# A change to a kernel

A Trainium2 kernel in Tile. Each change is traced through the code before it is run; then its result is given, and at the end why.

## The inputs

From the reference program:

~~~python
kernel_name = 'mk_adj_preln_d4_adj_256_4adb9f'
~~~

The reference program's inputs, by name, type and shape:

~~~text
x: float32 [128, 64, 256]
adj: float32 [64, 64]
L0_gnn_W1: float32 [512, 256]
L0_gnn_b1: float32 [512]
L0_gnn_g1: float32 [512]
L0_gnn_be1: float32 [512]
L0_gnn_W2: float32 [256, 512]
L0_gnn_b2: float32 [256]
L0_gnn_g2: float32 [256]
L0_gnn_be2: float32 [256]
L1_gnn_W1: float32 [256, 128]
L1_gnn_b1: float32 [128]
L1_gnn_W2: float32 [128, 256]
L1_gnn_b2: float32 [256]
L2_gnn_Wg0: float32 [256, 256]
L2_gnn_bg0: float32 [256]
L2_gnn_Wg1: float32 [256, 256]
L2_gnn_bg1: float32 [256]
L2_gnn_Wih: float32 [4, 1024, 256]
L2_gnn_Whh: float32 [4, 1024, 256]
L2_gnn_bih: float32 [4, 1024]
L2_gnn_bhh: float32 [4, 1024]
L3_gnn_W_lin: float32 [256, 256]
L3_gnn_W_val: float32 [256, 256]
L3_gnn_a: float32 [4, 64]
L3_gnn_W_out: float32 [256, 256]
L3_gnn_src: int32 [512]
L3_gnn_dst: int32 [512]
~~~

## The kernel

This version passes the check below. Parts that the changes do not touch are left out, as marked.

~~~python
from contextlib import ExitStack
import concourse.bass as bass
import concourse.tile as tile
from concourse import mybir
from concourse.masks import make_identity
from concourse._compat import with_exitstack
F32 = mybir.dt.float32
I32 = mybir.dt.int32
AF = mybir.ActivationFunctionType
ALU = mybir.AluOpType
AX = mybir.AxisListType
PSUM = bass.MemoryType.PSUM
# ... lines 13 to 18 left out
class Ops:
# ... lines 20 to 22 left out
    def tt(self, o, a, b, op):
        self.v.tensor_tensor(o, a, b, op=op)
    def add(self, o, a, b):
        self.tt(o, a, b, ALU.add)
    def sub(self, o, a, b):
        self.tt(o, a, b, ALU.subtract)
    def mul(self, o, a, b):
        self.tt(o, a, b, ALU.mult)
    def ts(self, o, a, s1, op0, s2=None, op1=None):
        if op1 is None:
            self.v.tensor_scalar(o, a, s1, None, op0=op0)
        else:
            self.v.tensor_scalar(o, a, s1, s2, op0=op0, op1=op1)
    def stt(self, o, a, s, b, op0, op1, acc=None):
        if acc is None:
            self.v.scalar_tensor_tensor(o, a, s, b, op0=op0, op1=op1)
        else:
            self.v.scalar_tensor_tensor(o, a, s, b, op0=op0, op1=op1, accum_out=acc)
# ... lines 41 to 46 left out
    def copy(self, o, a):
        self.v.tensor_copy(o, a)
    def recip(self, o, a):
        self.v.reciprocal(o, a)
def halve(sq):
    return dict(s1=0.0, op0=ALU.is_ge, s2=0.5, op1=ALU.subtract)
class Eig:
# ... lines 54 to 57 left out
        self.ps = ctx.enter_context(tc.tile_pool(name="eigps", bufs=2, space=PSUM))
        self.tiles = {}
    def t(self, name, *shape, dt=F32):
        key = (name, shape)
        if key not in self.tiles:
            n = "e_" + name + "_" + "_".join(map(str, shape))
            self.tiles[key] = self.pool.tile([64, *shape], dt, name=n)
        return self.tiles[key]
    def psum(self, n):
        return self.ps.tile([64, n], F32, name="eps")
# ... lines 68 to 96 left out
        self.J = t("J", 64)
        nc.gpsimd.iota(self.J[:], pattern=[[1, 64]], base=0, channel_multiplier=0,
                       allow_small_or_imprecise_dtypes=True)
        self.P = t("P", 1)
# ... lines 101 to 114 left out
        self.R = t("R", 1)
# ... lines 116 to 127 left out
    def tridiagonal(self, S):
        o, nc, t = self.o, self.nc, self.t
        ident = self.k.ident[:64, :64]
        AQ = t("AQ", 128)
        A, QT = AQ[:, 0:64], AQ[:, 64:128]
        o.copy(A, S)
        o.copy(QT, ident)
        E = t("E", 64)
# ... lines 136 to 138 left out
        ssq, h, q, b, nz, den, kap, uc, pu, hk, nwc, nuc, nku = (
            t("h_" + x, 1) for x in "ssq h q b nz den kap uc pu hk nwc nuc nku".split())
        nc.vector.memset(u[:], 0.0)
        for i in range(62):
# ... lines 143 to 146 left out
            rest = u[:, i + 2:64]
# ... lines 148 to 162 left out
            R = self.mm(uc[:].to_broadcast([64, 64]), AQ[:])
# ... lines 164 to 177 left out
        D = t("D", 64)
        self.row_of(D[:], dc[:])
        return D, E, QT
    def split(self, D, E):
# ... lines 182 to 250 left out
        NB, kq, bq = t("NB", 4), t("kq", 4), t("bq", 4)
# ... lines 252 to 313 left out
    def sweep(self):
        o, nc, t = self.o, self.nc, self.t
        L = self.leaf
# ... lines 317 to 400 left out
        C, S = s16("C"), s16("S")
# ... lines 402 to 405 left out
        sm1, df2, tb, tb2, q2, rt1, rt2, cs, k, qt, cond, rn, c1, sn, swap = (
            s1("b_" + s) for s in "sm df tb tb2 q rt1 rt2 cs k qt cond rn c1 sn swap".split())
# ... lines 408 to 413 left out
        o.ts(q2[:], sm1[:], **halve(0))
# ... lines 415 to 422 left out
        o.ts(q[:], df2[:], **halve(0))
        o.stt(cs[:], q[:], rt, df2[:], ALU.mult, ALU.add)
        o.ts(qt[:], tb[:], **halve(0))
        o.ts(x[:], cs[:], cs[:], ALU.mult)
        o.tt(cond[:], x[:], tb2[:], ALU.is_gt)
# ... lines 428 to 435 left out
        o.tt(swap[:], q2[:], q[:], ALU.is_equal)
# ... lines 437 to 442 left out
        o.cp(S[:], OM[:], sn[:].to_broadcast([64, 16]))
        o.cp(C[:], OM[:], c1[:].to_broadcast([64, 16]))
# ... lines 445 to 453 left out
        o.cp(d, OM[:], rt1[:].to_broadcast([64, 16]))
        o.cp(d[:, 1:16], OM[:, 0:15], rt2[:].to_broadcast([64, 15]))
# ... lines 456 to 458 left out
        o.cp(e, OL[:], x[:].to_broadcast([64, 16]))
# ... lines 460 to 469 left out
    def leaves(self, DE, n):
# ... lines 471 to 474 left out
        left, li = t("left", 1), t("lefti", 1, dt=I32)
        o.ts(left[:], self.leaf["l"][:], 64.0, ALU.is_lt)
        p = self.mm(self.ones[:], left[:])
# ... lines 478 to 488 left out
        o.ts(oh[:], self.J[:, 0:16], self.R[:], ALU.is_equal)
# ... lines 490 to 497 left out
    def merge(self, QT, lam, w, rho, N):
        o, nc, t = self.o, self.nc, self.t
        ident = self.k.ident[:64, :64]
        J = self.J
# ... lines 502 to 504 left out
        DR, lt, eq, P = s64("DR"), s64("lt"), s64("eq"), s64("P")
        self.row_of(DR[:], lam[:])
        o.ts(lt[:], DR[:], lam[:], ALU.is_lt)
        o.stt(eq[:], DR[:], lam[:], self.below[:], ALU.is_equal, ALU.mult)
# ... lines 509 to 513 left out
        o.ts(P[:], J[:], rank[:], ALU.is_equal)
        X = t("X", N, 4)
        for f, lhsT in ((0, QT[:]), (1, lam[:].to_broadcast([64, 64]))):
# ... lines 517 to 526 left out
        o.copy(X[:, :, 3], J[:, 0:N])
        az, NS, RM, DEF = (t("m_" + x, N) for x in "az NS RM DEF".split())
# ... lines 529 to 533 left out
        o.tt(tol[:], tol[:], x[:], ALU.max)
        o.ts(tol[:], tol[:], 8.0 * EPS, ALU.mult)
        o.ts(az[:], az[:], rho, ALU.mult)
        o.ts(NS[:], az[:], tol[:], ALU.is_gt)
# ... lines 538 to 540 left out
        CUR, NP, NN = t("CUR", 4), t("NP", 3), t("NN", 3)
        h, dt, tz, rot, u, c, s, c2, s2, a = (s1("d_" + x) for x in "h dt tz rot u c s c2 s2 a".split())
        MK = t("m_MK", N)
        nc.vector.memset(CUR[:], 0.0)
        nc.vector.memset(NP[:], 0.0)
        o.cp(CUR[:], NS[:, 0:1].to_broadcast([64, 4]), X[:, 0, :])
        for j in range(1, N):
            qc, dc, zc = (CUR[:, i:i + 1] for i in range(3))
            qn, dn, zn = (X[:, j, i:i + 1] for i in range(3))
            o.ts(h[:], zc, zc, ALU.mult, TINY, ALU.max)
            o.stt(h[:], zn, zn, h[:], ALU.mult, ALU.add)
            o.sub(dt[:], dn, dc)
            o.stt(tz[:], zn, zc, dt[:], ALU.mult, ALU.mult)
# ... lines 554 to 559 left out
            o.ts(s[:], zc, u[:], ALU.mult, 2.0, ALU.mult)
            o.ts(a[:], qn, s[:], ALU.mult)
            o.stt(NP[:, 0:1], qc, c[:], a[:], ALU.mult, ALU.subtract)
# ... lines 563 to 571 left out
            o.cp(X[:, j, 0:3], rot[:].to_broadcast([64, 3]), NN[:])
            o.ts(MK[:], J[:, 0:N], CUR[:, 3:4], ALU.is_equal, rot[:], ALU.mult)
            o.cp(X[:, :, 0:3], MK[:, :, None].to_broadcast([64, N, 3]), NP[:, None, :].to_broadcast([64, N, 3]))
            o.tt(DEF[:], DEF[:], MK[:], ALU.max)
            o.cp(CUR[:], NS[:, j:j + 1].to_broadcast([64, 4]), X[:, j, :])
        wide, R3 = t("m_wide", 3, 64), t("m_R3", 3, 64)
        self.widen(wide[:, 0, :], X[:, :, 1], N)
        self.widen(wide[:, 1, :], X[:, :, 2], N)
        self.widen(wide[:, 2, :], DEF[:], N)
        p = self.mm(self.FIRST[N][:].to_broadcast([64, 64]), wide[:].rearrange("p a b -> p (a b)"))
# ... lines 582 to 597 left out
        dn, last, gap, hi, rz, f, right, sg, org = (s1("s_" + x) for x in "dn last gap hi rz f right sg org".split())
# ... lines 599 to 601 left out
        o.ts(last[:], dn[:], FAR / 2, ALU.is_gt)
# ... lines 603 to 608 left out
        def secular(out, delta, at):
            o.ts(xx[:], delta, at, ALU.subtract)
# ... lines 611 to 613 left out
        o.ts(de[:], Dm[:], dcol[:], ALU.subtract)
# ... lines 615 to 617 left out
        o.stt(right[:], f[:], 0.0, nl[:], ALU.is_lt, ALU.mult)
        o.ts(sg[:], right[:], -2.0, ALU.mult, 1.0, ALU.add)
        o.copy(org[:], dcol[:])
        o.cp(org[:], right[:], dn[:])
        o.ts(de[:], Dm[:], org[:], ALU.subtract)
# ... lines 623 to 625 left out
        for b in range(30, -1, -1):
# ... lines 627 to 629 left out
            o.mul(st[:], st[:], sg[:])
            secular(f[:], de[:], st[:])
            o.ts(f[:], f[:], sg[:], ALU.mult, 0.0, ALU.is_lt)
# ... lines 633 to 635 left out
        o.mul(st[:], st[:], sg[:])
        o.ts(de[:], de[:], st[:], ALU.subtract)
# ... lines 638 to 641 left out
        num, off, V = s64("num"), s64("off"), s64("V")
# ... lines 643 to 645 left out
        o.ts(off[:], off[:], 0.0, ALU.is_gt)
        nc.vector.memset(xx[:], 1.0)
        o.ts(rr[:], D, dcol[:], ALU.subtract, -1.0, ALU.mult)
# ... lines 649 to 659 left out
        o.ts(x[:], zcol[:], **halve(0))
# ... lines 661 to 676 left out
    def vectors(self, S, U, UT):
        o, t = self.o, self.t
        D, E, QhT = self.tridiagonal(S)
        DE, n, PT, WS, rho = self.split(D, E)
        QT, lam = self.leaves(DE, n)
        self.merge(QT, lam, WS[:, 0:1], rho[:, 0:1], 32)
        QsT, V = self.merge(QT, lam, WS[:, 1:2], rho[:, 1:2], 64)
# ... lines 684 to 689 left out
R = 65
# ... lines 691 to 723 left out
class Plan:
# ... lines 725 to 768 left out
    def rest(self):
# ... lines 770 to 777 left out
class Fast:
    def __init__(self, tc, ctx, k):
        self.tc, self.nc, self.k = tc, k.nc, k
        self.o = Ops(k.nc)
        self.pool = ctx.enter_context(tc.tile_pool(name="fast", bufs=1))
        self.rows = ctx.enter_context(tc.tile_pool(name="fastr", bufs=2))
        self.ps = ctx.enter_context(tc.tile_pool(name="fastps", bufs=2, space=PSUM))
        self.psv = ctx.enter_context(tc.tile_pool(name="fastvps", bufs=1, space=PSUM))
        self.tiles = {}
    def t(self, name, p, *shape, dt=F32):
        if name not in self.tiles:
            self.tiles[name] = self.pool.tile([p, *shape], dt, name="f_" + name)
        return self.tiles[name]
    def mm(self, *terms, p=64, n=64):
        ps = self.ps.tile([p, n], F32, name="fps")
# ... lines 793 to 795 left out
    def act(self, out, a, f, **kw):
        return self.nc.scalar.activation(out, a, f, **kw)
    def sum(self, out, a, s, b, op0, op1=ALU.mult, name="junk"):
        n, w = a.shape[0], a.shape[-1]
        self.o.stt(self.t(name, 128, 64)[:n, 0:w], a, s, b, op0, op1, acc=out)
    def constants(self):
        o, nc, k, t = self.o, self.nc, self.k, self.t
        iota = lambda x, pat, base, m: nc.gpsimd.iota(x, pattern=pat, base=base, channel_multiplier=m,
                                                      allow_small_or_imprecise_dtypes=True)
        ident = k.ident
        self.J = t("J", 128, 64)
        iota(self.J[:], [[1, 64]], 0, 0)
# ... lines 808 to 816 stand in the diff
        self.JR = t("JR", 64, 64)
        o.copy(self.JR[:], ident[:64, 63::-1])
        self.I2 = t("I2", 64, 128)
        o.copy(self.I2[:, 0:64], ident[:64, :64])
        o.copy(self.I2[:, 64:128], ident[:64, :64])
        self.q, self.uw, self.ME = t("q", 128, 18, 4, 2), t("uw", 128, 4, 2), t("ME", 128, 2, 64)
        for x, v in ((self.q[:, 0, :, 0], 0.0), (self.q[:, 0, :, 1], 1.0), (self.q[:, 1, :, 0], 1.0),
# ... lines 824 to 832 left out
        o.ts(self.low[:], self.J[:64, :], self.P, ALU.is_lt)
# ... lines 834 to 842 left out
        iota(X[0:64, :], [[1, 64]], 1, 64)
        iota(X[64:128, :], [[1, 64]], 1, 64)
        o.ts(X[:], X[:], self.dl, ALU.mult, -2.0, ALU.add)
        self.HN = t("HN", 128, 64)
        o.ts(self.HN[:], self.J[:], -0.5, ALU.add, self.h, ALU.mult)
    def tridiagonal(self, S, made, plan):
        o, nc, t = self.o, self.nc, self.t
# ... lines 850 to 942 stand in the diff
        ident = self.k.ident[:64, :64]
        V, VT = t("V", 64, 64), t("VT", 64, 64)
        p = self.ps.tile([64, 64], F32, name="fps")
        nc.tensor.transpose(p[:], V[:], ident)
        self.act(VT[:], p[:], AF.Copy)
        kc = t("kc", 64, 1)
        self.sum(kc[:], self.KAPs, 1.0, ident, ALU.mult)
        N, NT, B = t("N0", 64, 64), t("NT0", 64, 64), t("B0", 64, 64)
        o.stt(N[:], self.mm((VT[:], VT[:]))[:], kc[:], self.low[:], ALU.mult, ALU.mult)
        p = self.ps.tile([64, 64], F32, name="fps")
        nc.tensor.transpose(p[:], N[:], ident)
        self.act(NT[:], p[:], AF.Copy)
        self.act(B[:], V[:], AF.Copy, scale=kc[:])
        for k in range(6):
            p = self.mm((NT[:], B[:]))
            B2 = t(f"B{(k + 1) % 3}", 64, 64)
            o.tt(B2[:], B[:], p[:], ALU.add if k else ALU.subtract)
            B = B2
            if k < 5:
                N2, NT2 = t(f"N{(k + 1) % 3}", 64, 64), t(f"NT{(k + 1) % 3}", 64, 64)
                self.act(N2[:], self.mm((NT[:], N[:]))[:], AF.Copy)
                self.act(NT2[:], self.mm((N[:], NT[:]))[:], AF.Copy)
                N, NT = N2, NT2
        self.GT = t("GT", 64, 64)
# ... lines 967 to 977 stand in the diff
        o.copy(NE[:], NB[:])
        o.ts(NE[:, 0:1], pe[:, 0:1], -1.0, ALU.mult)
        pd = self.mm((self.k.ones[:64, 0:64], DM[:]))
        D = t("D", 64, 64)
        o.copy(D[:], pd[:])
        ae, rr, ex = t("ae", 64, 64), t("rr", 64, 64), t("ex", 64, 64)
        o.mabs(ae[:], NE[:])
        o.copy(rr[:], ae[:])
        o.add(rr[:, 1:64], ae[:, 1:64], ae[:, 0:63])
        lo, hi, w, sc, mid = (t("c_" + s, 64, 1) for s in "lo hi w sc mid".split())
        o.sub(ex[:], D[:], rr[:])
        o.red(lo[:], ex[:], ALU.min)
        o.add(ex[:], D[:], rr[:])
        o.red(hi[:], ex[:], ALU.max)
# ... lines 992 to 997 left out
        o.mabs(ex[:], D[:])
        o.tt(ex[:], ex[:], ae[:], ALU.max)
        o.red(nrm[:], ex[:], ALU.max)
        o.mul(nrm[:], nrm[:], sc[:])
        Q = t("Q", 64, 2, 64)
        o.ts(Q[:, 0, :], D[:], mid[:], ALU.subtract, sc[:], ALU.mult)
# ... lines 1004 to 1013 left out
    def poly(self, X, each):
        o, nc, t = self.o, self.nc, self.t
        PB = t("PB", 128, 33, 64)
        W = t("W", 128, 64)
        o.ts(PB[:, 1, :], X, self.DD[:, 0:1], ALU.subtract)
        for s in range(1, 32):
            o.stt(W[:], X, self.DD[:, s:s + 1], PB[:, s, :], ALU.subtract, ALU.mult)
# ... lines 1021 to 1028 left out
    def values(self):
# ... lines 1030 to 1033 left out
        def signs(s):
            if s % 4 == 3:
                SG = self.SG = self.rows.tile([128, 4, 64], F32, name="f_SG", bufs=3)
# ... lines 1037 to 1041 left out
        sg = t("tws", 64, 3, 64)
        for i, y in enumerate((det[:], PB[0:64, 32, :], pb[:, 0:64])):
            self.act(sg[:, i, :], y, AF.Sign)
        o.mul(sg[:, 0, :], sg[:, 0, :], sg[:, 1, :])
        o.mul(sg[:, 0, :], sg[:, 0, :], sg[:, 2, :])
        for last, y in enumerate((sg[:, 0, :], self.SG[0:64, 3, :])):
# ... lines 1048 to 1053 left out
        o.stt(OH[:], self.TR[:], NN[:, 0:1], CM[:], ALU.is_lt, ALU.subtract)
        p = self.ps.tile([64, 65], F32, name="fps")
        nc.tensor.matmul(p[:, 0:64], OH[:], NN[:, 0:64], start=True, stop=True)
        nc.tensor.matmul(p[:, 64:65], CM[:], NN[:, 64:65], start=True, stop=True)
        c, L = t("v_c", 64, 1), t("v_L", 64, 1)
        self.sum(c[:], p[:, 0:64], self.TC[:], self.one[:], ALU.is_gt)
        o.add(c[:], c[:], p[:, 64:65])
        o.ts(L[:], c[:], self.dl, ALU.mult, -2.0, ALU.add)
        X1 = self.X0
        p = self.mm((self.I2[:], L[:]), p=128, n=1)
# ... lines 1064 to 1067 left out
        cf, c1, f0, f1, lam = (t("v_" + x, 64, 1) for x in "cf c1 f0 f1 lam".split())
        self.cf = cf
        self.sum(cf[:], F[:], 0.0, self.one[:], ALU.is_gt)
        o.ts(c1[:], cf[:], -1.0, ALU.add)
        J = self.J[:64, :]
        self.sum(f1[:], J, cf[:], F[:], ALU.is_equal, name="jk")
        self.sum(f0[:], J, c1[:], F[:], ALU.is_equal)
# ... lines 1075 to 1078 left out
        o.add(lam[:], L[:], c1[:])
        o.ts(lam[:], lam[:], -2.0, ALU.max, 2.0, ALU.min)
        self.lam = lam
    def twisted(self):
        o, nc, t = self.o, self.nc, self.t
        J = self.J[:64, :]
        nl = t("nl", 128, 1)
        o.copy(nl[:], self.mm((self.I2[:], self.lam[:]), p=128, n=1)[:])
        ME, M = self.ME, self.ME[:, 0, :]
        o.ts(M, self.DD[:], nl[:], ALU.subtract)
        q, qt = self.q, t("qt", 128, 2, 4, 2)
        rows = ME[:].rearrange("p t (c s) -> p t c s", c=4)
        for s in range(16):
            o.mul(qt[:], rows[:, :, :, s, None].to_broadcast([128, 2, 4, 2]), q[:, s + 1::-1, :, :][:, 0:2])
# ... lines 1093 to 1095 left out
        for c in (1, 2):
            o.mul(ut[:], q[:, 17:15:-1, c, :], uw[:, c, None, :].to_broadcast([128, 2, 2]))
# ... lines 1098 to 1102 left out
        o.mul(pt, q[:, 1:17].rearrange("p s c v -> p c v s"), uw[:, :, :, None].to_broadcast([128, 4, 2, 16]))
# ... lines 1104 to 1108 left out
        DR = t("DR", 128, 2, 64)
        D, R = DR[:, 0, :], DR[:, 1, :]
        o.mul(D, pc[:, 1:65], pr)
        o.mul(R[:, 0:63], pc[:, 0:63], pr[:, 1:64])
        pb = self.mm((self.k.ident[64:128, 64:128], DR[64:128].rearrange("p a b -> p (a b)")), n=128)
        g, RF, RB, OHr, z1, z = (t("w_" + x, 64, 64) for x in "g RF RB OH z1 z".split())
        gm, r, nn = (t("w_" + x, 64, 1) for x in "gm r nn".split())
        self.gm, self.nn = gm, nn
        o.sub(g[:], D[0:64, :], M[0:64])
        o.mul(RF[:], R[0:64, :], self.NE[:])
# ... lines 1119 to 1123 left out
        o.ts(OHr[:], g[:], gm[:], ALU.is_gt, 64.0, ALU.mult)
        o.add(OHr[:], OHr[:], J)
        o.red(r[:], OHr[:], ALU.min)
        o.ts(OHr[:], J, r[:], ALU.is_equal)
        o.stt(RF[:], J, r[:], RF[:], ALU.is_lt, ALU.mult)
        o.stt(RB[:], J, r[:], RB[:], ALU.is_gt, ALU.mult)
# ... lines 1130 to 1132 left out
        self.sum(nn[:], z[:], 1.0, z[:], ALU.mult)
        y, ri, inv = (t("w_" + x, 64, 1) for x in "y ri inv".split())
# ... lines 1135 to 1141 left out
        sx, sy, s, s2, hf, x = (t("g_" + n, 64, 1) for n in "sx sy s s2 hf x".split())
# ... lines 1143 to 1153 left out
        aa, a2, cand, clear, agree, use, sgn, z2, g1 = (
            t("g_" + n, 64, 1) for n in "aa a2 cand clear agree use sgn z2 g1".split())
# ... lines 1156 to 1163 left out
        zs = self.zs = t("w_zs", 64, 64)
        o.ts(zs[:], zn[:], sgn[:], ALU.mult)
# ... lines 1166 to 1172 left out
        o.tt(clear[:], x[:], x2[:], ALU.is_le)
        o.mul(clear[:], clear[:], z2[:])
        o.mul(x[:], s[:], s2[:])
        o.stt(agree[:], x[:], 0.0, clear[:], ALU.is_gt, ALU.max)
# ... lines 1177 to 1179 left out
        o.tt(self.signed[:], g1[:], agree[:], ALU.max)
    def verdict(self, U):
        o, nc, t = self.o, self.nc, self.t
        ok, c, x, y = (t("k_" + n, 64, 1) for n in "ok c x y".split())
        row, r2 = t("ex", 64, 64), t("rr", 64, 64)
# ... lines 1185 to 1194 left out
        o.tt(c[:], y[:], x[:], ALU.is_le)
        good(c[:])
        p = self.mm((self.lam[:].to_broadcast([64, 64]), self.k.ident[:64, :64]))
        o.copy(row[:], p[:])
        o.sub(r2[:, 0:63], row[:, 1:64], row[:, 0:63])
        o.red(x[:], r2[:, 0:63], ALU.min)
        o.ts(y[:], self.nrm[:], 3e-4, ALU.mult)
        o.tt(c[:], x[:], y[:], ALU.is_ge)
        good(c[:])
        o.mabs(r2[:, 0:63], self.NE[:, 0:63])
        o.red(x[:], r2[:, 0:63], ALU.min)
# ... lines 1206 to 1215 stand in the diff
        p = self.mm((U, U))
        o.sub(row[:], p[:], self.k.ident[:64, :64])
        o.mul(row[:], row[:], row[:])
        o.red(x[:], row[:], ALU.max)
        o.ts(c[:], x[:], 2e-5 ** 2, ALU.is_le)
        good(c[:])
        bad, li = t("k_bad", 64, 1), t("k_badi", 64, 1, dt=I32)
        o.ts(bad[:], ok[:], 1.0, ALU.not_equal)
# ... lines 1224 to 1226 left out
    def vectors(self, U, UT):
        o, nc, t = self.o, self.nc, self.t
        self.scale()
# ... lines 1230 to 1234 left out
        p = self.ps.tile([64, 64], F32, name="fps")
        nc.tensor.transpose(p[:], self.zs[:], self.k.ident[:64, :64])
        self.act(ZT[:], p[:], AF.Copy)
        o.copy(U, self.mm((self.GT[:], ZT[:]))[:])
        self.act(UT, self.mm((ZT[:], self.GT[:]))[:], AF.Copy)
        return self.verdict(U)
B, N, D = 128, 64, 256
P = 128
NB = 16
TPB = 4
BT = 512
E = 512
# ... lines 1247 to 1256 left out
class Kernel:
    def __init__(self, tc, ctx, io):
        self.tc, self.nc, self.ctx, self.io = tc, Engines(tc), ctx, io
        self.o = Ops(self.nc)
        self.const = ctx.enter_context(tc.tile_pool(name="const", bufs=1))
# ... lines 1262 to 1266 left out
    def act(self, out, a, f, **kw):
        self.nc.scalar.activation(out, a, f, **kw)
    def act_copy(self, out, a):
        self.act(out, a, AF.Copy)
    def move(self, out, a):
# ... lines 1272 to 1274 left out
        else:
            self.act(out, a, AF.Copy)
# ... lines 1277 to 1279 left out
    def begin(self):
        nc, o, io = self.nc, self.o, self.io
        self.ident = self.c("ident", P, P)
# ... lines 1283 to 1285 left out
        self.A, self.AT = self.c("A", N, N), self.c("AT", N, N)
# ... lines 1287 to 1289 left out
        for i in range(NB):
# ... lines 1291 to 1300 left out
    def adjacency(self, fast, plan):
# ... lines 1302 to 1307 left out
        self.S = self.c("S", N, N)
# ... lines 1309 to 1315 left out
        dd, An, Ah, L = t("dd", 2, N), t("An", N), t("Ah", N), t("L", N)
        V = lambda emit, *needs, busy=0.09, ready=0.22: plan.chain("V", emit, needs, busy, ready)
        now = {}
        def keep(name, a, b, p=64):
            now[name] = fast.mm((a, b), p=p)
        came = plan.chain("T", lambda: None, (), 0.0, 3.0)
# ... lines 1322 to 1328 left out
        q = plan.chain("S", lambda: self.act(y[:], dm[:], AF.Sqrt), [d], 0.13, 0.25)
        l = V(lambda: o.add(L[:], self.A[:], self.AT[:]), came)
        l = V(lambda: o.ts(L[:], L[:], -0.5, ALU.mult), l)
        l = V(lambda: o.stt(L[:], I, deg[:, 0:1], L[:], ALU.mult, ALU.add), l, deg0, ready=0.3)
        z = V(lambda: o.ts(pos[:], deg[:, 0:1], 0.0, ALU.is_gt), deg0)
# ... lines 1334 to 1339 left out
        d = V(lambda: o.ts(dd[:, 0, :], I, di[:, 0:1], ALU.mult), d, busy=0.15, ready=0.28)
        d = plan.chain("T", lambda: keep("s", L[:], dd[:, 0, :]), [d, l], 0.3, 0.5)
        made = V(lambda: o.ts(self.S[:], now["s"][:], di[:, 0:1], ALU.mult), d, busy=0.15, ready=0.28)
        V = lambda emit, *needs: plan.beside("V", emit, needs, 0.15, 0.3)
        a = V(lambda: o.add(An[:], self.A[:], I), came)
        d = V(lambda: o.ts(dd[:, 1, :], I, di[:, 1:2], ALU.mult), h)
        def hat():
            now["h"] = fast.psv.tile([P, N], F32, name="fvps")
            self.mm(now["h"][:N, :], An[:], dd[:, 1, :])
# ... lines 1349 to 1351 left out
        d = plan.beside("T", hat, [a, d], 0.3, 0.5)
        d = V(lambda: o.ts(Ah[:], now["h"][:N, :], di[:, 1:2], ALU.mult), d)
        d = plan.beside("T", both, [d], 0.3, 0.5)
        d = V(lambda: o.copy(self.BDH[0:64, 0:64], now["b"][0:64, :]), d)
        return made, V(lambda: o.copy(self.BDH[64:128, 64:128], now["b"][64:128, :]), d)
    def eigenvectors(self):
        nc = self.nc
        self.U, self.UT = self.c("U", N, N), self.c("UT", N, N)
# ... lines 1360 to 1366 stand in the diff
            fast.tridiagonal(self.S[:], made, plan)
            nc.ordered = True
            plan.emit()
            nc.ordered = False
            left = fast.vectors(self.U[:], self.UT[:])
            for bd, M in ((self.BDA, self.AT), (self.BDU, self.U), (self.BDUT, self.UT)):
                self.block_diagonal(bd, M[:], fast.psv, "fvps")
            plan.rest()
            plan.emit()
# ... lines 1376 to 1378 left out
            bad = nc.values_load(left[0:1, 0:1], min_val=0, max_val=64)
        with self.tc.If(bad < 1, preferred_fallthrough_block=False, label="holds") as holds:
            pass
        with holds.Else():
            with ExitStack() as ex:
                eig = Eig(self.tc, ex, self)
                eig.constants()
                eig.vectors(self.S[:], self.U[:], self.UT[:])
            with ExitStack() as cx:
                psum = cx.enter_context(self.tc.tile_pool(name="adjps", bufs=2, space=PSUM))
                self.block_diagonal(self.BDU, self.U[:], psum)
                self.block_diagonal(self.BDUT, self.UT[:], psum)
    def stage(self, pools, waits="pool"):
        cx = ExitStack()
        got = []
        for name, bufs in pools:
            kw = dict(space=PSUM) if name.endswith("ps") else {}
            got.append(cx.enter_context(self.tc.tile_pool(name=name, bufs=bufs, reuse_waits=waits, **kw)))
# ... lines 1397 to 1419 left out
    def norm(self, pool, i, h=None, by=None):
# ... lines 1421 to 1423 left out
        for j in range(TPB):
            self.act(h[:, j, :], self.X[i][:, j, :], AF.Relu, scale=r[:, j:j + 1], bias=m[:, j:j + 1])
# ... lines 1426 to 1451 left out
            p = psum.tile([P, BT], F32, name="ps")
# ... lines 1453 to 1500 left out
    def open0(self, ctx):
# ... lines 1502 to 1506 left out
        for i in range(1, NB):
            self.load_x(i)
        self.W0 = W1, self.weights(w, "w0_2", io["L0_gnn_W2_t"])
        self.v0 = [self.columns(w, "w0_" + n, io["L0_gnn_" + n]) for n in "b1 g1 be1 b2 g2 be2".split()]
        self.st1 = w.tile([P, 4, NB, 6], F32, name="st1")
        self.sums = w.tile([P, 2, 2, NB], F32, name="sums")
# ... lines 1513 to 1516 left out
    def hidden0(self, plan, mixes):
        pool, used, banks = self.p0, {}, []
        for lo, hi in ((0, 1), (1, 4), (4, 8), (8, 12), (12, 16)):
            r, m, steps = self.norms(pool, range(lo, hi))
            came = [plan.event(4.5 + 1.5 * (i + (i > 0))) for i in range(lo, min(hi, 4))]
            d, first = [], (hi - lo) * TPB
            for n, (engine, emit) in enumerate(steps):
                if n < first:
                    d.append(plan.beside(engine, emit, [came[n // TPB]] if came else [], 0.36, 0.45, urgent=not lo))
                else:
                    d = [plan.beside(engine, emit, d, 0.12, 0.25, urgent=not lo)]
            for i in range(lo, hi):
                banks += self.hidden_block(i, r[:, i - lo], m[:, i - lo], plan, d + used.get(i - 3, []) + [mixes], used)
        self.features0(plan, banks, used)
    def hidden_block(self, i, r, m, plan, needs, used):
        nc, pool, psum, W1 = self.nc, self.p0, self.ps0, self.W0[0]
        beside, now = plan.beside, {}
        def relu(j):
            if j == 0:
                now["z"] = pool.tile([P, 4, BT], F32, name="z", bufs=3)
                now["h"] = now["z"][:, 0:2, :].rearrange("p c (t d) -> p (c t) d", d=D)
            self.act(now["h"][:, j, :], self.X[i][:, j, :], AF.Relu, scale=r[:, j:j + 1], bias=m[:, j:j + 1])
# ... lines 1539 to 1543 left out
        def product(hc, k, kc):
            if k == kc == 0:
                now["p", hc] = psum.tile([P, BT], F32, name="ps")
            s = slice(D * k, D * k + D)
            self.mm(now["p", hc][:, s], W1[:, kc, hc * P:(hc + 1) * P], now["z"][:, 2 + kc, s], kc == 0, kc == 1)
        h = [beside("S", lambda j=j: relu(j), needs, 0.52, 0.6) for j in range(TPB)]
        mixed = []
        for dc in range(2):
            bank = []
            x = beside("T", lambda dc=dc: mix(dc, 0), h, 0.5, 0.6, bank)
            x = beside("T", lambda dc=dc: mix(dc, 1), [x], 0.5, 0.66)
            x = beside("S", lambda dc=dc: self.act(now["z"][:, 2 + dc, :], now["m", dc][:], AF.Copy), [x], 0.55, 0.65)
# ... lines 1556 to 1558 left out
        for hc in range(4):
            bank = []
            x = beside("T", lambda hc=hc: product(hc, 0, 0), mixed, 0.43, 0.43, bank)
            for k, kc in ((0, 1), (1, 0), (1, 1)):
                x = beside("T", lambda hc=hc, k=k, kc=kc: product(hc, k, kc), [x], 0.43, 0.6 if k and kc else 0.43)
            used[i].append(x)
            bank.append(beside("V", lambda hc=hc: nc.vector.bn_stats(self.st1[:, hc, i, :], now["p", hc][:]), [x],
                               0.62, 0.7, urgent=i >= NB - 2))
            bank.append(beside("S", lambda hc=hc: self.act(self.hidden(i, hc), now["p", hc][:], AF.Copy),
# ... lines 1568 to 1570 left out
    def features0(self, plan, made, used):
        nc, o, pool, psum, W2 = self.nc, self.o, self.p0, self.ps0, self.W0[1]
        b1, g1, be1, b2, g2, be2 = self.v0
        beside, w = plan.beside, self.w0
# ... lines 1575 to 1588 left out
        for i in range(NB):
            now = {}
            def relu(hc, i=i, now=now):
                if hc == 0:
                    now["z"] = pool.tile([P, 4, BT], F32, name="z", bufs=3)
                self.act(now["z"][:, hc, :], self.hidden(i, hc), AF.Relu, scale=sc1[:, hc:hc + 1],
# ... lines 1595 to 1601 left out
            def product(oc, k, kc, i=i, now=now):
                if ("p", oc) not in now:
                    now["p", oc] = psum.tile([P, BT], F32, name="ps")
                s = slice(D * k, D * k + D)
                self.mm(now["p", oc][:, s], W2[:, kc, oc * P:(oc + 1) * P], now["z"][:, kc, s], kc == 0, kc == 3)
            def out(oc, i=i, now=now):
                self.act(self.part(i, oc), now["p", oc][:], AF.Copy, accum_out=s1[:, oc, i:i + 1])
            def square(oc, i=i, now=now):
                self.act(now["p", oc][:], now["p", oc][:], AF.Square, bias=less[:, oc:oc + 1],
                         accum_out=s2[:, oc, i:i + 1])
# ... lines 1612 to 1614 left out
            for oc in range(2):
                bank, x = [], None
                if i == 0 and oc == 0:
                    for n in range(14):
                        x = beside("T", busy, [x] if n else used[15], 0.49, 0.49, None if n else bank)
                for k in range(2):
                    for kc in range(4):
                        x = beside("T", lambda oc=oc, k=k, kc=kc, f=product: f(oc, k, kc), [z[kc]] + ([x] if x else []),
# ... lines 1623 to 1634 left out
                else:
                    x = beside("S", lambda oc=oc, f=square: f(oc), [e] + shifted, 0.65, 0.8)
# ... lines 1637 to 1642 left out
        sequence([("V", lambda: o.red(mean, s1, ALU.add)),
                  ("V", lambda: o.red(var, s2, ALU.add)),
                  ("V", lambda: o.ts(mean, mean, 1.0 / (NB * BT), ALU.mult)),
                  ("V", lambda: o.add(q, mean, less[:])),
                  ("V", lambda: o.mul(q, q, q)),
                  ("V", lambda: o.stt(var, var, 1.0 / (NB * BT), q, ALU.mult, ALU.subtract)),
# ... lines 1649 to 1654 left out
    def features1(self, i):
        sc2, sh2 = self.affine2
        for oc in range(2):
            self.act(self.part(i, oc), self.part(i, oc), AF.Identity, scale=sc2[:, oc:oc + 1], bias=sh2[:, oc:oc + 1])
    def layers12(self):
        nc, o, io = self.nc, self.o, self.io
        cx, (w, pool, psum, ps2, ps0) = self.stage([("l1w", 1), ("l1", 2), ("l1ps", 4), ("l1bps", 2), ("l1eps", 2)])
        with cx:
            tables = self.mixes2(w, psum)
            self.w3 = self.ctx.enter_context(self.tc.tile_pool(name="l3w", bufs=1, side="right"))
            first, *rest = self.layer2(pool, psum, ps2, ps0)
            self.layer1(pool, psum, ps2, ps0, tables, first)
            for step in rest:
# ... lines 1668 to 1673 left out
    def layer1(self, pool, psum, ps2, ps0, tables, after):
# ... lines 1675 to 1678 left out
        p = psum.tile([P, BT], F32, name="ps")
# ... lines 1680 to 1685 left out
            p = psum.tile([P, BT], F32, name="ps")
# ... lines 1687 to 1691 left out
        def second(i):
            g = gs.pop(i)
            y = ys[i] = pool.tile([P, 2, 2, D], F32, name="y")
            for k in range(2):
# ... lines 1696 to 1698 left out
                o.add(y[:, k, :, :], p[:], b2[:, None, :].to_broadcast([P, 2, D]))
        def back(i):
            y = ys.pop(i)
            ps = [psum.tile([P, 2, D], F32, name="ps") for r in range(2)]
# ... lines 1703 to 1716 left out
        p = psum.tile([P, BT], F32, name="ps")
# ... lines 1718 to 1725 left out
        for i in range(NB + 1):
            if i < NB:
# ... lines 1728 to 1732 left out
            if i + 1 < NB:
                mixed(i + 1)
            if i < NB:
# ... lines 1736 to 1738 left out
            if i + 3 < NB:
                self.end0(i + 3, ps0)
            if i + 2 < NB:
# ... lines 1742 to 1745 left out
            if i == NB - 1:
# ... lines 1747 to 1759 left out
            p = psum.tile([P, BT], F32, name="ps")
# ... lines 1761 to 1763 left out
            p = psum.tile([P, BT], F32, name="ps")
# ... lines 1765 to 1768 left out
            p = psum.tile([P, BT], F32, name="ps")
# ... lines 1770 to 1804 left out
                p = psum.tile([P, BT], F32, name="ps")
# ... lines 1806 to 1824 left out
        cx, (w, wq, gp, tp, zp, psum, pst) = self.stage([("lsw", 1), ("lswq", 1), ("lsg", 2), ("lst", 2), ("lsz", 2),
                                                         ("lsps", 7), ("lstps", 1)], "tile")
# ... lines 1827 to 1897 left out
    def lstm(self, p, t, ch, Ws):
        o = self.o
        gp, tp, zp, psum, bias = self.lp
        w0, w1, H = ch["w0"], ch["w1"], self.nodes(ch["q"])
        nw = w1 - w0
        W = nw * 16
# ... lines 1904 to 1906 left out
        T = tp.tile([P, 4, 256], F32, name="ls_tx")[:, :, 0:W].rearrange("p n (w b) -> p n w b", b=16)
# ... lines 1908 to 1920 left out
        def gates(xs, fs):
# ... lines 1922 to 1924 left out
                    ps = psum.tile([P, BT], F32, name="ps")
# ... lines 1926 to 1935 left out
            def product(m, bank, first):
                if first:
                    banks[bank] = psum.tile([P, 2, 256], F32, name="ps")
                for i, x in enumerate(xs):
                    for j, (A, Bm) in enumerate(parts):
                        out = banks[bank][:, i, 0:W]
                        if len(Bm[m].shape) == 3:
                            out = out.rearrange("p (w b) -> p w b", b=16)
                        self.nc.tensor.matmul(out, A[m][:, x, :], Bm[m], start=first and i == 0 and j == 0,
                                              stop=i == n - 1 and j == len(parts) - 1, skip_group_check=True)
                return banks[bank][:, 0:n, 0:W]
# ... lines 1947 to 1949 left out
            U = self.u_.next().rearrange("p (x w) -> p x w", x=2)[:, 0:n, 0:W]
# ... lines 1951 to 1984 left out
    def edges(self, w, pool, psum):
# ... lines 1986 to 1993 left out
        row, col = pool.tile([P, E], F32, name="ed_row"), pool.tile([P, 2, 4], F32, name="ed_col")
        o.copy(row[:], ri)
        o.copy(col[:], ci[:])
        J, C = pool.tile([P, E], F32, name="ed_J"), pool.tile([P, 4], F32, name="ed_C")
# ... lines 1998 to 2010 left out
        ps = [psum.tile([P, E], F32, name="pe") for x in range(2)]
# ... lines 2012 to 2056 left out
    def layer3(self):
        nc, o, io = self.nc, self.o, self.io
        cx, (w,) = self.stage([("l3x", 1)], "tile")
        with cx:
            cy, pools = self.stage([("l3", 2), ("l3v", 2), ("l3s", 1), ("l3r", 6), ("l3ps", 5), ("l3cps", 1), ("l3yps", 1)], "tile")
            with cy:
# ... lines 2063 to 2067 left out
                WQV = w.tile([P, 2, 2 * D], F32, name="w3_qv")
# ... lines 2069 to 2074 left out
                WQV = self.sums3(w, WQV)
                self.queries(st, 0, WQV, *pools)()
                for g in range(8 * NG):
# ... lines 2078 to 2091 left out
                    if ahead:
                        rest = self.queries(st, ahead, WQV, *pools)
# ... lines 2094 to 2096 left out
                        p = pools[4].tile([P, BT], F32, name="ps")
# ... lines 2098 to 2111 left out
            p = psum.tile([P, BT], F32, name="ps")
# ... lines 2113 to 2115 left out
        A = [[hT[:, k, 256 * t:256 * t + 256] for k in range(2)] for t in range(2)]
        S = sp.tile([P, 2, 256], F32, name="hS")
# ... lines 2118 to 2131 left out
    def queries(self, st, i, WQV, pool, vp, sp, rp, psum, psc, psy):
        nc, o, (A, S1, S2, S3) = self.nc, self.o, st["sums", i]
        Q = st["Q", i] = rp.tile([P, TPB, D], F32, name="Q", bufs=1)
        V = st["V", i] = rp.tile([P, TPB, D], F32, name="XV", bufs=7)
        banks = {}
        def product(a, m, bank, first):
            if first:
                banks[bank] = psum.tile([P, 2, D], F32, name="ps")
            for u in range(2):
                nc.tensor.matmul(banks[bank][:, u, :], a[:, u * P:(u + 1) * P], WQV[m], start=first and u == 0,
                                 stop=u == 1, skip_group_check=True)
            return banks[bank][:]
        Z, U = V[:, 0:2, :], V[:, 2:4, :]
# ... lines 2145 to 2150 left out
        def rest():
# ... lines 2152 to 2176 left out
                p = psum.tile([P, E], F32, name="ps")
# ... lines 2178 to 2191 left out
    def turn(self, st, WO, pools):
# ... lines 2193 to 2195 left out
        W = [self.spread(st, v, c, *pools) for c in (0, 2)]
# ... lines 2197 to 2201 left out
        p = psum.tile([P, 4, P], F32, name="ps")
# ... lines 2203 to 2206 left out
        W = [self.spread(st, v + 1, 0, *pools)]
        p = psum.tile([P, P], F32, name="ps")
# ... lines 2209 to 2216 left out
        p = psum.tile([P, 4, P], F32, name="ps")
# ... lines 2218 to 2225 left out
        W = [self.spread(st, v + 2, 0, *pools)]
        self.weighted(st, v, *pools)
        late = lambda: None
        for v in range(8 * NG - 8, 8 * NG + 2):
# ... lines 2230 to 2234 left out
            if v + 1 < 8 * NG:
                W = [self.spread(st, v + 1, 0, *pools)]
# ... lines 2237 to 2266 left out
        p = psum.tile([P, 4, P], F32, name="ps")
# ... lines 2268 to 2276 left out
    def spread(self, st, g, c, pool, vp, sp, rp, psum, psc, psy):
        at, i = st["at", g // 8], g % 8
        W = []
# ... lines 2280 to 2286 left out
        A = psum.tile([P, 2, HEADS, N], F32, name="ps")
# ... lines 2288 to 2294 left out
    def weighted(self, st, g, pool, vp, sp, rp, psum, psc, psy):
        a, V = st["a", g], st["V", g // 2]
        yp = psy.tile([P, 2, E], F32, name="y2")
# ... lines 2298 to 2312 left out
            p = psum.tile([P, 2, D], F32, name="ps")[:, 0:hi - lo, :]
# ... lines 2314 to 2317 left out
        def add():
            for p, lo, hi in parts:
                x = self.X[g // 2][:, 2 * (g % 2) + lo:2 * (g % 2) + hi, :]
                self.o.add(x, x, p)
                self.nc.sync.dma_start(out[(2 * g + lo) * P:(2 * g + hi) * P, :].rearrange("(t p) d -> p t d", p=P), x)
# ... lines 2323 to 2369 left out
~~~

## The check

Each version is built for the chip and then run in the instruction-level simulator with its race detector on. The run must end, and the outputs must be finite and agree with the reference within bounds. A version can fail by a data race, a semaphore race, a deadlock, NaN or inf, wrong values, a read of memory that it has not written, or a refusal by the build. The simulator fills memory that was never written with NaN and refuses most reads of bytes that still belong to an earlier tile. Tile gives a tile its slot at its first write; tiles of one tag take their slots in the order in which the code first writes them, while other ready work may be reordered; a deadlock over slots is found when the kernel is built.

## Change 1, to the kernel above

~~~diff
--- before.py
+++ after.py
@@ -808,9 +808,8 @@
         self.P128 = t("P", 128, 1)
         iota(self.P128[:], [[0, 1]], 0, 1)
         self.P = self.P128[:64]
-        self.MK, self.E0 = t("MK", R, 64), t("E0", R, 1)
-        o.ts(self.MK[:], self.J[:R, :], self.P128[:R], ALU.is_gt)
-        o.ts(self.E0[:], self.P128[:R], 0.0, ALU.is_equal)
+        self.MK = t("MK", 64, 64)
+        o.ts(self.MK[:], self.J[:64, :], self.P, ALU.is_gt)
         self.TR, self.TC = t("TR", 64, 64), t("TC", 64, 1)
         iota(self.TR[:], [[-1, 64]], 63, 0)
         iota(self.TC[:], [[0, 1]], 63, -1)
@@ -850,93 +849,106 @@
         ident = self.k.ident
         A = self.A = t("A", R, 64)
         m = t("SR", 64, 64)
-        OA, TT, KAP, V = t("OA", R, 64, 2), t("TT", R, 64), t("KAP", R, 64), t("V", 64, 64)
-        for x in (A, KAP, V):
+        NB, OA, KAP, V = t("NB", 64, 64), t("OA", 64, 64, 2), t("KAP", 64, 64), t("V", 64, 64)
+        nc.vector.memset(OA[:], 1.0)
+        for x in (A, NB, KAP, V):
             nc.vector.memset(x[:], 0.0)
-        self.x0, self.v = ([t(f"{n}{i}", R, 66) for i in range(2)] for n in ("x0", "v"))
-        for x in (*self.x0, *self.v):
+        self.left, self.right = ([t(f"{n}{i}", R, 66) for i in range(2)] for n in ("L", "R"))
+        self.ex = [t(f"EX{i}", R, 2, 64) for i in range(2)]
+        for x in (*self.left, *self.right, *self.ex):
             nc.gpsimd.memset(x[:], 0.0)
-        self.ja = t("ja", R, 64)
-        self.s0, self.r, self.dd, self.xc = (t("h_" + x, R, 1) for x in "s0 r d xc".split())
+        for c in (63, 62):
+            self.unit(c)
+        self.ja = t("ja", 64, 64)
+        self.s0, self.r, self.dd, self.sg, self.qh, self.qs = (t("h_" + x, 64, 1) for x in "s0 r d q qh qs".split())
         now = {}
         go = plan.chain
         def keep(name, a, b):
             now[name] = self.mm((a, b))
         def row():
-            now["p"] = self.ps.tile([R, 64], F32, name="fps")
-            nc.tensor.matmul(now["p"][:], self.wide(ident[0:R, 63:64]), A[:], start=True, stop=True)
+            now["p"] = self.ps.tile([P, 64], F32, name="fps")[:R]
+            nc.tensor.matmul(now["p"], ident[0:R, 63:64].to_broadcast([R, R]), A[:], start=True, stop=True)
         d = go("T", lambda: keep("p", S, self.JR[:]), [made], 0.3, 0.5)
         d = go("V", lambda: o.copy(m[:], now["p"][:]), [d], 0.15, 0.28)
         d = go("T", lambda: keep("p", self.JR[:], m[:]), [d], 0.3, 0.5)
         rest = go("V", lambda: o.copy(A[0:64], now["p"][:]), [d], 0.15, 0.28)
         d = go("T", row, [rest], 0.3, 0.5)
+        rest = go("V", lambda: o.mul(self.ex[1][0:64, 1, :], A[0:64, 63:64].to_broadcast([64, 64]),
+                                        self.MK[:, 63:64].to_broadcast([64, 64])), [rest], 0.09, 0.25)
         def first():
-            x = now["x"] = self.rows.tile([R, 65], F32, name="f_x", bufs=6)
-            o.copy(x[:, 0:63], now["p"][:, 0:63])
+            x = now["x", 63] = self.rows.tile([64, 65], F32, name="f_x", bufs=6)
+            o.copy(x[:, 0:63], now["p"][0:64, 0:63])
         row = go("V", first, [d], 0.15, 0.28)
-        h = go("S", lambda: self.square(now, 63), [row], 0.34, 0.42)
+        h = go("S", lambda: self.square(now["x", 63], 63), [row], 0.34, 0.42)
         for c in range(63, 1, -1):
             row, h, rest = self.householder(c, now, go, row, h, rest)
-    def wide(self, column):
-        return column.to_broadcast([R, R])
-    def square(self, now, w):
-        x = now["x"]
+    def unit(self, c):
+        self.nc.gpsimd.tensor_copy(self.ex[c % 2][0:64, 0, :], self.k.ident[0:64, c - 1:c].to_broadcast([64, 64]))
+    def square(self, x, w):
         self.act(self.ja[:, 0:w], x[:, 0:w], AF.Square, accum_out=x[:, w:w + 1])
     def householder(self, c, now, go, row, h, rest):
         o, nc, t = self.o, self.nc, self.t
-        ident, A = self.k.ident, self.A
-        OA, TT, KAP, V = t("OA", R, 64, 2), t("TT", R, 64), t("KAP", R, 64), t("V", 64, 64)
-        s0, r, dd, xc, x0, v = self.s0, self.r, self.dd, self.xc, self.x0[c % 2], self.v[c % 2]
-        x = lambda a, b: now["x"][:, a:b]
-        q, tt, kap = OA[:, c, 0:1], TT[:, c:c + 1], KAP[:, c:c + 1]
+        A, ex = self.A, self.ex
+        NB, OA, KAP, V = t("NB", 64, 64), t("OA", 64, 64, 2), t("KAP", 64, 64), t("V", 64, 64)
+        s0, r, dd, q, qh, qs, left, right = (self.s0, self.r, self.dd, self.sg, self.qh, self.qs,
+                                             self.left[c % 2], self.right[c % 2])
+        x = lambda a, b: now["x", c][:, a:b]
+        nx = lambda a, b: now["x", w][:, a:b]
+        nb, kap = NB[:, c - 1:c], KAP[:, c:c + 1]
         e, w = 0.001 * c, c - 1
-        def product(name, column):
-            now[name] = self.ps.tile([R, 64], F32, name="fps")
-            nc.tensor.matmul(now[name][:, 0:c], self.wide(column), A[:, 0:c], start=True, stop=True)
-        def copied(name, scale):
-            now[name] = self.rows.tile([R, 64], F32, name="f_" + name)
-            self.act(now[name][:, 0:c], now["zp"][:, 0:c], AF.Copy, scale=scale)
+        def products():
+            zy = now["zy"] = self.ps.tile([P, 64], F32, name="fps")
+            nc.tensor.matmul(zy[:, 0:c], ex[c % 2][:].rearrange("p a b -> p (a b)"), A[:, 0:c], start=True, stop=True)
+        def row_z():
+            now["z"] = self.rows.tile([64, 64], F32, name="f_z", bufs=1)
+            self.act(now["z"][:, 0:c], now["zy"][0:64, 0:c], AF.Copy)
         def row_uA():
-            now["uA"] = self.rows.tile([R, 64], F32, name="f_uA")
-            o.stt(now["uA"][:, 0:c], now["zq"][:, 0:c], tt, now["yp"][:, 0:c], ALU.mult, ALU.add)
+            now["uA"] = self.rows.tile([64, 64], F32, name="f_uA", bufs=1)
+            o.stt(now["uA"][:, 0:c], now["z"][:, 0:c], nb, now["zy"][64:128, 0:c], ALU.mult, ALU.add)
         def row_uk():
-            nc.sync.dma_start(V[c:c + 1, 0:c], now["x"][0:1, 0:c])
-            now["uk"] = self.rows.tile([R, 64], F32, name="f_uk")
+            nc.sync.dma_start(V[c:c + 1, 0:c], now["x", c][0:1, 0:c])
+            now["uk"] = self.rows.tile([64, 64], F32, name="f_uk", bufs=1)
             self.act(now["uk"][:, 0:c], x(0, c), AF.Copy, scale=kap)
+        def side(out, a, scale):
+            nc.gpsimd.tensor_scalar(out, a[0:1, 0:c], scale, None, op0=ALU.mult)
         def outer():
-            p = now["p"] = self.ps.tile([R, 64], F32, name="fps")
-            nc.tensor.matmul(p[:, 0:c], x0[:, 0:R], v[:, 0:c], start=True, stop=False)
-            nc.tensor.matmul(p[:, 0:c], v[:, 0:R], x0[:, 0:c], start=False, stop=True)
-        def row_x():
-            now["x"] = self.rows.tile([R, 65], F32, name="f_x", bufs=6)
-            o.stt(x(0, w), now["uk"][:, 0:w], v[:, w:c], now["z"][:, 0:w], ALU.mult, ALU.add)
+            p = now["p"] = self.ps.tile([P, 64], F32, name="fps")[:R]
+            nc.tensor.matmul(p[:, 0:c], left[:, 0:R], right[:, 0:c], start=True, stop=True)
+        def row_x1():
+            now["x", w] = self.rows.tile([64, 65], F32, name="f_x", bufs=6)
+            o.stt(nx(0, w), now["uk"][:, 0:w], now["uA"][:, w:c], now["z"][:, 0:w], ALU.mult, ALU.subtract)
+        zy = go("T", products, [rest], 0.25, 0.45)
         sq = go("S", lambda: self.act(s0[:], x(c, c + 1), AF.Sqrt), [h], 0.13, 0.25)
-        sg = go("V", lambda: o.ts(q, x(c - 1, c), **halve(0)), [row], 0.09, 0.25)
-        m = go("V", lambda: o.mul(xc[:], A[:, c:c + 1], self.MK[:, c:c + 1]), [rest], 0.09, 0.25)
-        z = go("T", lambda: product("zp", ident[0:R, c - 1:c]), [rest], 0.13, 0.38)
-        y = go("T", lambda: product("yp", xc[:]), [m], 0.13, 0.38)
-        oa = go("S", lambda: self.act(OA[:, c, 1:2], x(c - 1, c), AF.Copy, scale=q), [row, sg], 0.13, 0.25)
-        zs = go("S", lambda: copied("zq", q), [z, sg], 0.15, 0.27 + e)
+        oa = go("S", lambda: self.act(OA[:, c, 1:2], x(c - 1, c), AF.Copy), [row], 0.13, 0.25)
+        sg = go("V", lambda: o.ts(q[:], x(c - 1, c), **halve(0)), [row], 0.09, 0.25)
+        g = go("V", lambda: o.mul(qh[:], q[:], x(c, c + 1)), [sg, h], 0.09, 0.25)
         d = go("V", lambda: o.recip(r[:], s0[:]), [sq], 0.09, 0.25)
-        d = go("V", lambda: o.stt(tt, r[:], x(c, c + 1), s0[:], ALU.mult, ALU.add), [d, h], 0.09, 0.25)
-        zc = go("S", lambda: copied("z", 1.0), [z], 0.15, 0.27 + e)
-        uA = go("V", row_uA, [d, zs, y], 0.12 + e, 0.25 + e)
-        d = go("V", lambda: o.stt(x(c - 1, c + 1), OA[:, c, :], tt, x(c - 1, c + 1), ALU.mult, ALU.add), [d, oa],
+        qr = go("S", lambda: self.act(qs[:], s0[:], AF.Copy, scale=q[:]), [sq, sg], 0.13, 0.25)
+        zs = go("S", row_z, [zy], 0.14, 0.27 + e)
+        b = go("V", lambda: o.stt(nb, r[:], qh[:], qs[:], ALU.mult, ALU.add), [d, g, qr], 0.09, 0.25)
+        d = go("V", lambda: o.stt(x(c - 1, c + 1), OA[:, c, :], nb, x(c - 1, c + 1), ALU.mult, ALU.add), [b, oa],
                0.09, 0.25)
-        u = go("S", lambda: self.act(x0[:, 0:c], x(0, c), AF.Copy, scale=self.E0[:]), [d], 0.16, 0.3 + e)
+        uA = go("V", row_uA, [b, zy, zs], 0.12 + e, 0.25 + e)
         k = go("V", lambda: o.recip(kap, x(c, c + 1)), [d], 0.09, 0.25)
         uk = go("S", row_uk, [k], 0.16, 0.32 + e)
-        d = go("V", lambda: self.sum(dd[:], now["uA"][:, 0:c], 0.5, x(0, c), ALU.mult), [uA, d], 0.2 + e, 0.28 + e)
-        d = go("V", lambda: o.stt(v[:, 0:c], now["uk"][:, 0:c], dd[:], now["uA"][:, 0:c], ALU.mult, ALU.subtract),
-               [d, uk], 0.15 + e, 0.26 + e)
-        p = go("T", outer, [d, u], 0.25, 0.47)
+        sides = [go("P", lambda: side(left[64:65, 0:c], now["uA"], -1.0), [uA], 0.15, 0.4)]
+        sides += [go("P", lambda out=out: side(out, now["x", c], KAP[0:1, c:c + 1]), [k], 0.15, 0.4)
+                  for out in (left[0:1, 0:c], right[64:65, 0:c])]
+        d = go("V", lambda: self.sum(dd[:], now["uA"][:, 0:c], kap, x(0, c), ALU.mult), [uA, k], 0.2 + e, 0.28 + e)
+        v = go("V", lambda: o.stt(right[0:64, 0:c], x(0, c), dd[:], now["uA"][:, 0:c], ALU.mult, ALU.subtract),
+               [d], 0.12 + e, 0.26 + e)
         if c > 2:
-            row = go("V", row_x, [d, zc], 0.15 + e, 0.22 + e)
-            row = go("V", lambda: o.stt(x(0, w), v[:, 0:w], now["uk"][:, w:c], x(0, w), ALU.mult, ALU.add),
-                     [row], 0.15 + e, 0.25 + e)
-            h = go("S", lambda: self.square(now, w), [row], 0.28 + e, 0.36 + e)
-        rest = go("V", lambda: o.stt(A[0:c, 0:c], now["p"][0:c, 0:c], KAP[0:c, c:c + 1], A[0:c, 0:c], ALU.mult, ALU.add),
-                  [p, k], 0.12 + e, 0.22 + e)
+            row = go("V", row_x1, [uk], 0.12 + e, 0.26 + e)
+        p = go("T", outer, [v] + sides, 0.25, 0.45)
+        if c > 2:
+            row = go("V", lambda: o.stt(nx(0, w), right[0:64, 0:w], now["uk"][:, w:c], nx(0, w), ALU.mult, ALU.subtract),
+                     [row, v], 0.12 + e, 0.25 + e)
+            h = go("S", lambda: self.square(now["x", w], w), [row], 0.28 + e, 0.36 + e)
+            m = go("V", lambda: o.stt(ex[w % 2][0:64, 1, :], now["p"][0:64, w:c].to_broadcast([64, 64]), A[0:64, w:c],
+                                         self.MK[:, w:c].to_broadcast([64, 64]), ALU.add, ALU.mult), [p], 0.12, 0.25)
+        rest = go("V", lambda: o.add(A[0:c, 0:c], A[0:c, 0:c], now["p"][0:c, 0:c]), [p], 0.12 + e, 0.22 + e)
+        if c > 3:
+            go("P", lambda: self.unit(c - 2), [zy], 0.15, 0.4)
         return row, h, rest
     def reflectors(self):
         o, nc, t = self.o, self.nc, self.t
@@ -967,11 +979,8 @@
         o.sub(self.GT[:, ::-1], ident, self.mm((B[:], V[:]))[:])
     def scale(self):
         o, nc, t = self.o, self.nc, self.t
-        NB, A = t("SR", 64, 64), self.A[:64, :]
-        OA, TT = t("OA", R, 64, 2)[:64], t("TT", R, 64)[:64, :]
-        self.KAPs = t("KAP", R, 64)[:64, :]
-        nc.vector.memset(NB[:], 0.0)
-        o.mul(NB[:, 1:63], OA[:, 2:64, 0], TT[:, 2:64])
+        NB, A = t("NB", 64, 64), self.A[:64, :]
+        self.KAPs = t("KAP", 64, 64)[:]
         DM, NE = t("DM", 64, 64), t("NE", 64, 64)
         o.mul(DM[:], A, self.k.ident[:64, :64])
         pe = self.mm((self.k.ident[:64, 1:2].to_broadcast([64, 64]), A))
@@ -1206,10 +1215,10 @@
         o.ts(y[:], self.nrm[:], 1e-5, ALU.mult)
         o.tt(c[:], x[:], y[:], ALU.is_ge)
         good(c[:])
-        NB, OA = t("SR", 64, 64), t("OA", R, 64, 2)[:64]
+        NB, OA = t("NB", 64, 64), t("OA", 64, 64, 2)
         o.mul(r2[:, 0:62], NB[:, 1:63], NB[:, 1:63])
         o.ts(r2[:, 0:62], r2[:, 0:62], 1.0 - 2.0 ** -18, ALU.mult)
-        o.stt(row[:, 0:62], OA[:, 2:64, 1], 4.0, OA[:, 2:64, 1], ALU.mult, ALU.mult)
+        o.mul(row[:, 0:62], OA[:, 2:64, 1], OA[:, 2:64, 1])
         o.tt(r2[:, 0:62], row[:, 0:62], r2[:, 0:62], ALU.is_lt)
         o.red(c[:], r2[:, 0:62], ALU.min)
         good(c[:])
@@ -1360,7 +1369,7 @@
         with ExitStack() as ex:
             fast = Fast(self.tc, ex, self)
             fast.constants()
-            plan = Plan(dict(T=0.6, S=0.3, V=0.3), 5)
+            plan = Plan(dict(T=0.6, S=0.3, V=0.3, P=0.0), 5)
             made, mixes = self.adjacency(fast, plan)
             self.open0(ex)
             self.hidden0(plan, mixes)
~~~

### Trace

1. Hunks in order.
- Constants: `MK` shrinks from [65,64] to [64,64]; `E0` goes.
- Tridiagonal: tiles `NB`, `L0/L1`, `R0/R1` [65,66] and `EX0/EX1` [65,2,64] come in; `x0`, `v`, `TT` go. `OA` and `KAP` drop to 64 rows. Row tiles `f_z`, `f_uA`, `f_uk` take bufs=1, and `f_x` stays at 6. "fps" tiles become 128 partitions. GpSimd gains copies and `tensor_scalar`.
- `scale`: reads `NB` directly.
- Verdict: new `NB`, and OA squared.
- Plan: key `P=0.0`.

2. Is the new algebra the same reflection? With x = row c of A, h = x·x and q = ±0.5, `nb` = r·(q·h) + s0·q = 2·q·s0 = ±|x|. `OA[:,c,:]` is (1, x[c-1]), because of `memset(OA[:], 1.0)` and the ScalarE copy into slot 1. The update gives u[c-1] = x[c-1]+nb and slot c = h + x[c-1]·nb = u·u/2, so kap is its reciprocal. `uA` = z·nb + y, with z = row c-1 of A and y = x·A, which is u·A. `dd` = kap·(uA·u). The update wanted is uk_i(dd·u_j − uA_j) − uA_i·uk_j. `outer` contracts 65 rows: row 0 gives uk_i·right_j, row 64 gives (−uA_i)·uk_j, and rows 1 to 63 of `left` are zero by memset. It matches.

3. Is the next row right? `row_x1` forms uk·uA[w] − z; the second `stt` forms v·uk[w] − that = z + v·uk[w] − uk·uA[w], which is row w of the updated A. `nx` writes `now["x", w]` while `x` reads `now["x", c]`, so the two rows do not mix.

4. Does `products` read the right `ex`?
- c=63: `ex[1]` slot 0 from `unit(63)` = ident column 62; slot 1 from the `mul` with MK[:,63], ones for p<63.
- c=62: `unit(62)` filled ex[0]; slot 1 comes from `m` at c=63, (p+A)[:,62] masked to p<62.
- Middle, c=30: unit was queued at c=32 and `m` at c=31.
- c=2: unit was queued at c=4 (`c > 3`), `m` at c=3. c=3 takes its unit from c=5.
Row 64 of `ex` and of `A` is zero by memset. Every byte has a writer.

5. Could stale columns hurt? `left[0:1, 0:c]` leaves columns c and c+1 from the step two earlier, so rows at or beyond c of `p` are finite garbage. `rest` reads only `p[0:c, 0:c]`, and `m` multiplies rows at or beyond w by MK zeros. Column 64 of `left` was memset. Closed.

6. Can the emission order break a value? The plan's body is left out; what the printed `needs` carry is checked.
- `outer` needs v and all three sides; the next `products` needs `rest`, which needs `outer`. So `left`, `right` and `uA` are not overwritten early, and parity gives another step of margin.
- `unit(c-2)` needs `zy`, which closes the overwrite of slot 0. Its use two steps later is not a listed need; it comes ahead of the sides of step c-1 on the same P chain, and those gate `outer`.
- `m` is not in the needs of `products`, but it is chained on V just before `rest`, with the same need.
- `row_x1` lists only uk; its `uA` is earlier on V.
These last three rest on a chain keeping each engine's calls in order, which the name and all call sites fit.

7. Do the one-slot row tiles lock up? `f_z` for c is written after zy(c), after rest(c+1) on V; the last readers of the old z, `row_uA` and `row_x1`, come earlier on V. Old `uk` is last read by the second row `stt`, and `row_uk(c)` needs kap(c), which descends from that row. Old `uA` is read by V and by a P side that gates `outer`. Each release precedes its successor, so no cycle appears. `f_x` with six slots needs only two or three live.

8. PSUM. "fps" has two slots. Per step `zy` and `p` alternate: the next zy takes the slot whose readers were `row_z` and `row_uA`, the next p the slot read by `m` and `rest`, all earlier. ScalarE reads zy[0:64] and VectorE zy[64:128], and `uA` also needs `zs`; quadrants differ and the reads are ordered as well. Each matmul is start and stop in one, so no accumulation group stays open.

9. Operand legality.
- `row_uA` has z in SBUF at partition 0 and zy in PSUM at 64: one PSUM tensor input, one SBUF tensor input. The Trainium skill's Vector page makes its hang rule depend on two SBUF tensor inputs in different quadrants, so it does not apply.
- `m` reads one PSUM tensor plus SBUF MK and scalar A, all from partition 0.
- GpSimd touches SBUF only: `uA`, `x`, `KAP`, `left`, `right`, `ex`, `ident`. PSUM is avoided.
- A P side reads partition 0 and writes partition 64. The GPSIMD page has core k own sixteen partitions for ordinary compute and does not say that input and output starts must agree. An open doubt; start 64 is itself an ordinary quadrant start.
- fp32 matmul with K=65, M=128, N≤63 fits one bank.

10. Downstream names. `NB` is written in columns 1 to 62 (c−1 for c=63..2), and 0 and 63 are zero by memset; `scale` needs exactly that, and the sign matches the former q·tt. `KAP` columns 0 and 1 stay zero, and `KAPs` covers 64 rows. Formerly OA held x·(±0.5), so 4·OA² was x²; now OA holds x and OA² is the same test. "SR" is only `m` now. `self.sg` avoids the existing `self.q` used in `twisted`. No printed line still uses E0, TT or the 65-row MK.

11. Space: four [65,66] tiles replace four, EX adds 1024 bytes per partition and NB 256, TT removes 256, and rows fall from 2048 to 768. No growth.

12. A zero row would give inf·0 in `nb`; the former `tt` multiplied r by the same h, so exposure is unchanged in form. Poor rounding would meet the verdict, which falls back to `Eig`.

13. Weighing: no certain fault. The riskiest new access is the P writes to row 64 of `left` and `right`, closed for order by `[v] + sides` on `outer`. Remaining doubt: hidden plan and engine-wrapper support for P, and the partition shift on GpSimd. The forecast is a pass.

Verdict before the run: it passes the check (chance of passing: 79 in 100).

### Result

The version passed the check.

## Why change 1 passed

A near version produced NaN or inf:

~~~text
NonfiniteError: f_v_f1_2933 has 59 nonfinite elements, 92.1875%
~~~

From that version to this one:

~~~diff
--- before.py
+++ after.py
@@ -933,5 +933,5 @@
         uk = go("S", row_uk, [k], 0.16, 0.32 + e)
         sides = [go("P", lambda: side(left[64:65, 0:c], now["uA"], -1.0), [uA], 0.15, 0.4)]
-        sides += [go("P", lambda: side(out, now["x", c], KAP[0:1, c:c + 1]), [k], 0.15, 0.4)
+        sides += [go("P", lambda out=out: side(out, now["x", c], KAP[0:1, c:c + 1]), [k], 0.15, 0.4)
                   for out in (left[0:1, 0:c], right[64:65, 0:c])]
         d = go("V", lambda: self.sum(dd[:], now["uA"][:, 0:c], kap, x(0, c), ALU.mult), [uA, k], 0.2 + e, 0.28 + e)
~~~

The easiest place to break is the pair of GpSimd calls that fill row 0 of `left` and row 64 of `right`. `outer` contracts `left[:, 0:R]` with `right[:, 0:c]`. Row 0 supplies uk_i·v_j, row 64 supplies −uA_i·uk_j, and rows 1 to 63 of `left` keep the zeros of `nc.gpsimd.memset(x[:], 0.0)`.

The two calls come from one comprehension and run later, when the plan emits them. `lambda out=out:` fixes each call's own target. The deciding rule is Python's closure rule, seen in the code: without the default, both lambdas read the loop variable's last value, `right[64:65, 0:c]`.

In the near version `right[64:65, 0:c]` is therefore written twice and `left[0:1, 0:c]` never. Row 0 of `left` stays zero, so `outer` loses uk_i·v_j and `A` is updated wrongly at each of the 62 steps. The message, `f_v_f1_2933 has 59 nonfinite elements` (59 of 64, 92.1875%), names a tile of `values`, far downstream. The path from a wrong `A` to NaN or inf there is likely overflow or a bad reciprocal, and no run shows the step. Unwritten memory is not the cause, since `left` was zeroed.

The `[v] + sides` needs of `outer` were alike in both versions.

On a chip. No chip run of this version is shown, and a pass in the simulator leaves that open.

The trace in hindsight. The forecast was right. Step 2 decided it: the algebra holds once row 0 of `left` holds uk. It assumed that write and never tested which target each deferred lambda gets; step 13 named only the P writes to row 64 of `left` and `right`, and closed those for order only.

Step 6 rests on the left-out body of `Plan`, on a guess that a chain keeps each engine's order. The pass settles P's support in the plan and engine wrapper as far as building and simulating go. On step 9's partition shift, Q7 cores count from the operand's start partition, so partition 0 in and 64 out is an ordinary form.

To carry over. When deferred lambdas are built in a loop or comprehension, check that each binds its own loop variable, for example through a default argument, and that every buffer the loop names really gets a writer; a zeroed buffer hides the missing write until far downstream.
